# A change to a kernel

A Trainium2 kernel in Tile for eight cores. Each change is traced through the code before it is run; then its result is given, and at the end why.

## The inputs

From the reference program:

~~~python
kernel_name = 'mk_xattn_ffn_d2_seqx_r4_b1f57e'
~~~

The reference program's inputs, by name, type and shape, before any split over the cores:

~~~text
x: bfloat16 [16, 128, 256]
ctx_1024: bfloat16 [16, 128, 256]
L0_xattn_Wq: bfloat16 [256, 256]
L0_xattn_Wkv: bfloat16 [256, 512]
L0_xattn_Wout: bfloat16 [256, 256]
L0_ffn_clip_x: bfloat16 [1]
L0_ffn_clip_down: bfloat16 [1]
L0_ffn_w_gate: bfloat16 [704, 256]
L0_ffn_w_up: bfloat16 [704, 256]
L0_ffn_w_down: bfloat16 [256, 704]
L1_xattn_igate_kernel: bfloat16 [768, 4]
L1_xattn_igate_bias: bfloat16 [4]
L1_xattn_fgate_kernel: bfloat16 [768, 4]
L1_xattn_fgate_bias: bfloat16 [4]
L1_xattn_rms_scale: bfloat16 [64]
L1_ffn_gate_w: bfloat16 [256, 8]
L1_ffn_w1: bfloat16 [8, 256, 1024]
L1_ffn_w3: bfloat16 [8, 256, 1024]
L1_ffn_w2: bfloat16 [8, 1024, 256]
~~~

## The kernel

This version passes the check below. Parts that the changes do not touch are left out, as marked.

~~~python
from contextlib import ExitStack
from concourse import bass, mybir
import concourse.tile as tile
from concourse.dve_ops import TENSOR_MUL_SAT
from concourse.kernels.custom_comms.operand import DstId, remote_transfer
from concourse.libnrt import TRN2_NUM_CORES_PER_NODE, PhysicalAddress, get_dma_mask_from_physical, logical_to_physical_core_id
F32 = mybir.dt.float32
BF = mybir.dt.bfloat16
F16 = mybir.dt.float16
I32 = mybir.dt.int32
U32 = mybir.dt.uint32
ACT = mybir.ActivationFunctionType
ALU = mybir.AluOpType
AX = mybir.AxisListType
P = 128
RG = [list(range(8))]
R16 = 1536.0
ARMS = 2 * TRN2_NUM_CORES_PER_NODE
def route(arm):
    first = arm.logical - arm.logical % 8
    phys = [logical_to_physical_core_id(first + r, arm.node_id_4 & 1, trn_type="TRN2") for r in range(8)]
    return arm.logical % 8, phys[0], [get_dma_mask_from_physical(p, phys[0]) for p in phys]
def input_shard_spec():
    b = (("core_a", "core_b", "hbm"), None, None)
    return {"x": b, "ctx_1024": b}
def kernel(tc, ins, outs):
    nc = tc.nc
    with ExitStack() as st:
        _body(tc, nc, ins, outs, st)
def _body(tc, nc, ins, outs, st):
    V, S, G, T, SY = nc.vector, nc.scalar, nc.gpsimd, nc.tensor, nc.sync
    big = st.enter_context(tc.sbuf_pool(name="big", bufs=1))
    kp = st.enter_context(tc.sbuf_pool(name="kp", bufs=1))
    sm = st.enter_context(tc.sbuf_pool(name="sm", bufs=1))
    front = ExitStack()
    con = front.enter_context(tc.sbuf_pool(name="con", bufs=1))
# ... lines 37 to 39 left out
    slots = {}
    consts = {}
    def const(en, v):
        if (en, v) not in consts:
            r = en.alloc_register(f"c{v}")
            en.reg_mov(r, v)
            consts[en, v] = r
        return consts[en, v]
    S.preload_act_table_set("natural_log_exp_and_others")
    x = con.tile([P, 2, 256], BF, name="x")
    SY.dma_start(out=x[:], in_=x_d.rearrange("b p d -> p b d"))
    cx = con.tile([P, 2, 256], BF, name="cx")
    S.dma_start(out=cx[:], in_=c_d.rearrange("b p d -> p b d"))
    wkv = con.tile([P, 2, 512], BF, name="wkv")
    SY.dma_start(out=wkv[:], in_=ins["L0_xattn_Wkv"].rearrange("(k p) n -> p k n", p=P))
    wq = con.tile([P, 2, 256], BF, name="wq")
    SY.dma_start(out=wq[:], in_=ins["L0_xattn_Wq"].rearrange("(k p) n -> p k n", p=P))
    wnat = []
    for i, nm in enumerate(("L0_ffn_w_gate", "L0_ffn_w_up")):
        t = con.tile([P, 6, 256], BF, name=f"wn{i}")
# ... lines 60 to 63 left out
    wdn = con.tile([P, 2, 704], BF, name="wdn")
    SY.dma_start(out=wdn[:], in_=ins["L0_ffn_w_down"].rearrange("(k p) n -> p k n", p=P))
    wo = con.tile([P, 2, 256], BF, name="wo")
    SY.dma_start(out=wo[:], in_=ins["L0_xattn_Wout"].rearrange("(k p) n -> p k n", p=P))
    clip = con.tile([P, 2], BF, name="clip")
    SY.dma_start(out=clip[:, 0:1], in_=ins["L0_ffn_clip_x"][:].unsqueeze(0).to_broadcast([P, 1]))
    SY.dma_start(out=clip[:, 1:2], in_=ins["L0_ffn_clip_down"][:].unsqueeze(0).to_broadcast([P, 1]))
    gk = con.tile([P, 2, 6, 4], BF, name="gk")
    SY.dma_start(out=gk[:, 0], in_=ins["L1_xattn_igate_kernel"].rearrange("(k p) h -> p k h", p=P))
    SY.dma_start(out=gk[:, 1], in_=ins["L1_xattn_fgate_kernel"].rearrange("(k p) h -> p k h", p=P))
    gb = con.tile([8, 2], BF, name="gb")
# ... lines 75 to 77 left out
    rms = con.tile([P, 64], BF, name="rms")
    SY.dma_start(out=rms[:], in_=ins["L1_xattn_rms_scale"][:].unsqueeze(0).to_broadcast([P, 64]))
    gw = con.tile([P, 2, 8], BF, name="gw")
    SY.dma_start(out=gw[:], in_=ins["L1_ffn_gate_w"].rearrange("(k p) e -> p k e", p=P))
    moe_w = []
    for e in range(8):
        moe_w.append((
            big.tile([P, 2, 1024], BF, name=f"w1_{e}"),
            big.tile([P, 2, 1024], BF, name=f"w3_{e}"),
            big.tile([P, 8, 256], BF, name=f"w2_{e}"),
# ... lines 88 to 94 left out
    def moe_load(n, after=None):
        for _ in range(min(n, len(moe_q))):
            t, src = moe_q.pop(0)
            d = SY.dma_start(out=t[:], in_=src)
            if after is not None:
                tc.add_manual_dep(d.ins, after.ins.name, mybir.DependencyInfo(mybir.DependencyClass.Sync, mybir.DependencyReason.DATA), reason="pace")
                after = None
            elif last[0] is not None:
                tc.add_manual_dep(d.ins, last[0].ins.name, mybir.DependencyInfo(mybir.DependencyClass.NoSync, mybir.DependencyReason.DATA), reason="order")
            last[0] = d
    moe_load(4)
    zer = kp.tile([P, 512], BF, name="zer")
    V.memset(zer[:], 0.0)
    idb = kp.tile([P, P], BF, name="idb")
    G.memset(idb[:], 0.0)
    G.affine_select(out=idb[:], in_=idb[:], pattern=[[-1, P]], compare_op=ALU.not_equal, fill=1.0, base=0, channel_multiplier=1)
    idh = con.tile([P, P], F16, name="idh")
    G.tensor_copy(idh[:], idb[:])
    evn = con.tile([P, 2], F32, name="evn")
    G.memset(evn[:], 1.0)
    for q in range(4):
        r = slice(32 * q, 32 * q + 32)
        G.affine_select(out=evn[r, 0:1], in_=evn[r, 0:1], pattern=[[0, 1]], compare_op=ALU.is_ge, fill=0.0, base=15, channel_multiplier=-1)
        G.affine_select(out=evn[r, 1:2], in_=evn[r, 1:2], pattern=[[0, 1]], compare_op=ALU.is_ge, fill=0.0, base=-16, channel_multiplier=1)
    oh32 = con.tile([P, 8], BF, name="oh32")
    G.memset(oh32[:], 0.0)
    for q in range(4):
        r = slice(32 * q, 32 * q + 32)
        G.affine_select(out=oh32[r], in_=oh32[r], pattern=[[1, 8]], compare_op=ALU.not_equal, fill=1.0, base=0, channel_multiplier=-1)
    vau = con.tile([P, 2, 16, 17], F16, name="vau")
    G.memset(vau[:, :, :, 16:17], 1.0)
    mneg = []
    for q in range(4):
        t = con.tile([P, 2, 32], BF, name=f"mneg{q}")
        G.memset(t[:], 0.0)
        mneg.append(t)
    ones = con.tile([P, P], BF, name="ones")
    V.memset(ones[:], 1.0)
    onef = con.tile([P, P], F32, name="onef")
    V.memset(onef[:], 1.0)
    noh = con.tile([40, 8], BF, name="noh")
    G.tensor_scalar(out=noh[:], in0=oh32[0:40], scalar1=-1.0, scalar2=None, op0=ALU.mult)
    M2 = con.tile([40, P], BF, name="M2")
    G.memset(M2[:], 0.0)
    A2 = con.tile([40, P], BF, name="A2")
    G.memset(A2[:], 0.0)
    tri = con.tile([P, P], BF, name="tri")
    G.affine_select(out=tri[:], in_=ones[:], pattern=[[1, P]], compare_op=ALU.is_gt, fill=0.0, base=0, channel_multiplier=-1)
    neg = con.tile([P, 4, P], BF, name="neg")
    G.affine_select(out=neg[:], in_=zer[:].rearrange("p (a b) -> p a b", a=4), pattern=[[0, 4], [1, P]], compare_op=ALU.is_ge, fill=-1e30, base=0, channel_multiplier=-1)
    ioti = con.tile([P, 256], I32, name="ioti")
    G.iota(ioti[:], pattern=[[1, 256]], base=0, channel_multiplier=0)
    iob = kp.tile([P, 256], BF, name="iob")
    G.tensor_copy(iob[:], ioti[:])
    io8 = con.tile([P, 8], F32, name="io8")
    G.tensor_copy(io8[:], ioti[:, 0:8])
    idf = con.tile([P, P], F32, name="idf")
    G.tensor_copy(idf[:], idb[:])
    ots = [kp.tile([P, 2, 256], BF, name=f"ot{q}") for q in range(2)]
    ST1 = [kp.tile([P, 2, P], BF, name=f"ST1{e}") for e in range(8)]
    wm = []
    for i in range(2):
        t = sm.tile([P, 6], F32, name=f"wmx{i}")
        G.memset(t[64:128, 5:6], 1.0)
        wm.append(t)
    ln_t = {}
    def ln_bn(xin, b, tag):
        if tag not in ln_t:
            ln_t[tag] = (sm.tile([P, 2, 6], F32, name=f"st6{tag}"), sm.tile([P, 2, 2], F32, name=f"mv{tag}"), sm.tile([P, 2, 1], F32, name=f"lv{tag}"), sm.tile([P, 2, 1], F32, name=f"rs{tag}"))
        V.bn_stats(ln_t[tag][0][:, b], xin(b))
    def ln_ag(b, tag):
        V.bn_aggr(ln_t[tag][1][:, b], ln_t[tag][0][:, b])
    def ln_stats(xin, b, tag):
        ln_bn(xin, b, tag)
        ln_ag(b, tag)
    def ln_eps(bs, tag):
        st6, mv, lv, rs = ln_t[tag]
        V.tensor_scalar(out=lv[:, bs], in0=mv[:, bs, 1:2], scalar1=1e-5, scalar2=None, op0=ALU.add)
    def ln_rstd(bs, tag):
        st6, mv, lv, rs = ln_t[tag]
        S.activation(lv[:, bs], lv[:, bs], ACT.Ln)
        S.activation(rs[:, bs], lv[:, bs], ACT.Exp, scale=-0.5)
    def ln_apply(xin, dst, b, tag):
        st6, mv, lv, rs = ln_t[tag]
        V.tensor_scalar(out=dst[:, b], in0=xin(b), scalar1=mv[:, b, 0:1], scalar2=rs[:, b], op0=ALU.subtract, op1=ALU.mult)
    wT, sws, ivs, q16s = [], [], [], []
    for i in range(2):
        wT.append(con.tile([P, 2, 704], BF, name=f"wT{i}"))
        sws.append(sm.tile([P, 6], F32, name=f"sw{i}"))
        ivs.append(sm.tile([P, 6], F32, name=f"iv{i}"))
        q16s.append(con.tile([P, 6, 256], F16, name=f"q16{i}", tag=f"q16{i}"))
    dmx = sm.tile([P, 2], F32, name="dmx")
    dsc = sm.tile([P, 2], F32, name="dsc")
    div = sm.tile([P, 2], F32, name="div")
    d16 = con.tile([P, 2, 704], F16, name="d16", tag="d16")
    wdT = con.tile([P, 6, 256], BF, name="wdT")
    def w_reduce(i, part):
        lo, hi, n_p = ((0, 2, P), (2, 4, P), (4, 5, P), (5, 6, 64))[part]
        V.tensor_reduce(out=wm[i][:n_p, lo:hi], in_=wnat[i][:n_p, lo:hi], axis=AX.X, op=ALU.max, apply_absolute_value=True)
    def w_scale(i):
        V.tensor_scalar(out=sws[i][:], in0=wm[i][:], scalar1=1.0 / 127.0, scalar2=None, op0=ALU.mult)
        V.reciprocal(ivs[i][:], sws[i][:])
        for c in range(6):
            n_p = P if c < 5 else 64
            G.tensor_scalar(out=q16s[i][:n_p, c], in0=wnat[i][:n_p, c], scalar1=ivs[i][:n_p, c : c + 1], scalar2=R16, op0=ALU.mult, op1=ALU.add)
    def w_int(i):
        V.tensor_scalar(out=wnat[i][:, 0:5], in0=q16s[i][:, 0:5], scalar1=R16, scalar2=127.0, op0=ALU.subtract, op1=ALU.min)
        V.tensor_scalar(out=wnat[i][0:64, 5], in0=q16s[i][0:64, 5], scalar1=R16, scalar2=127.0, op0=ALU.subtract, op1=ALU.min)
    def d_reduce(k):
        V.tensor_reduce(out=dmx[:, k : k + 1], in_=wdn[:, k], axis=AX.X, op=ALU.max, apply_absolute_value=True)
    def d_scale():
        V.tensor_scalar(out=dsc[:], in0=dmx[:], scalar1=1.0 / 127.0, scalar2=None, op0=ALU.mult)
        V.reciprocal(div[:], dsc[:])
        for k in range(2):
            G.tensor_scalar(out=d16[:, k], in0=wdn[:, k], scalar1=div[:, k : k + 1], scalar2=R16, op0=ALU.mult, op1=ALU.add)
    def d_int():
        for k in range(2):
            V.tensor_scalar(out=wdn[:, k], in0=d16[:, k], scalar1=R16, scalar2=dsc[:, k : k + 1], op0=ALU.subtract, op1=ALU.mult)
    EN = mybir.EngineType
    cur = [None]
    def small(shape, dt, name):
        return cur[0].tile(shape, dt, name=name, tag="sml", bufs=2)
    def one(shape, dt, name):
        return cur[0].tile(shape, dt, name=name, tag="one", bufs=5)
    dum = [None]
    def warm(n):
        for _ in range(n):
            T.matmul(dum[0][:], lhsT=zer[:, 0:P], rhs=zer[:], start=True, stop=True)
    def act_copy(o, i):
        S.activation(o, i, ACT.Identity)
    def transposed(src, idt, dt, name, engines, by="k", alloc=one, out_dt=None):
        dst = [con.tile([P, 2, P], out_dt or dt, name=f"{name}{h}") for h in range(2)]
        for h in range(2):
            pt = alloc([P, 2, P], dt, f"p{name}{h}")
            for g in range(2):
                k, b = (h, g) if by == "k" else (g, h)
                T.transpose(pt[:, g], src[:, b, k * P : k * P + P], idt[:])
            engines[h](dst[h][:], pt[:])
        return dst
    def flat(t):
        return t[:].rearrange("p b n -> p (b n)")
    def w_transpose(i, k):
        pt = one([P, 704], BF, "ptw")
        for c in range(6):
            n_p = P if c < 5 else 64
            T.transpose(pt[:, c * P : c * P + n_p], wnat[i][:n_p, c, k * P : k * P + P], idb[:n_p, :n_p])
        S.activation(wT[i][:, k], pt[:], ACT.Identity)
    def d_transpose(g):
        pt = one([P, 3, 256], BF, "ptd")
        for c3 in range(3):
            c = 3 * g + c3
            n_p = P if c < 5 else 64
            for k in range(2):
                T.transpose(pt[:n_p, c3, k * P : k * P + P], wdn[:, k, c * P : c * P + n_p], idb[:])
        if g == 0:
            S.activation(wdT[:, 0:3], pt[:], ACT.Identity)
        else:
            S.activation(wdT[:, 3:5], pt[:, 0:2], ACT.Identity)
            S.activation(wdT[0:64, 5], pt[0:64, 2], ACT.Identity)
    psA = ExitStack()
    cur[0] = psA.enter_context(tc.psum_pool(name="psA", bufs=1))
    dum[0] = cur[0].tile([P, 512], F32, name="dumA")
    ordered = ExitStack()
    ordered.enter_context(tc.manual_schedule(engines={EN.PE, EN.DVE, EN.Activation}))
    if True:
# ... lines 260 to 262 left out
        warm(5)
        xb = lambda b: x[:, b]
        xn = con.tile([P, 2, 256], F16, name="xn")
        ln_stats(xb, 0, "a")
        ln_stats(xb, 1, "a")
        ln_eps(slice(0, 2), "a")
        cxT = transposed(cx, idb, BF, "cxT", (act_copy, V.tensor_copy))
        ln_rstd(slice(0, 2), "a")
        warm(2)
        kT = [con.tile([P, 2, 256], F16, name=f"kT{par}") for par in range(2)]
# ... lines 273 to 275 left out
        for t in range(2):
# ... lines 277 to 280 left out
            if t == 0:
                for par in range(2):
                    S.activation(kT[par][:, t], pk[:], ACT.Copy, scale=evn[:, par : par + 1])
        xnT = transposed(xn, idh, F16, "xnT", (V.tensor_copy, act_copy))
        for par in range(2):
            V.tensor_scalar(out=kT[par][:, 1], in0=pks[1][:], scalar1=evn[:, par : par + 1], scalar2=None, op0=ALU.mult)
        qT = [con.tile([P, 256], F16, name=f"qT{t}") for t in range(2)]
        for t in range(2):
            pq = one([P, 256], F32, "pq")
            for k in range(2):
                T.matmul(pq[:], lhsT=wq[:, k, t * P : t * P + P], rhs=flat(xnT[k]), start=(k == 0), stop=(k == 1))
            (act_copy if t == 0 else V.tensor_copy)(qT[t][:], pq[:])
        def v_proj(b):
            pv = small([P, 256], F32, "pv")
            for k in range(2):
                T.matmul(pv[:], lhsT=cxT[k][:, b], rhs=wkv[:, k, 256:512], start=(k == 0), stop=(k == 1))
            S.activation(vau[:, b, :, 0:16], pv[:].rearrange("p (h d) -> p h d", d=16), ACT.Identity)
        x1 = [con.tile([P, 256], F32, name=f"x1{b}") for b in range(2)]
        x1b = lambda b: x1[b][:]
        po_t = [None, None]
        def s_unit(b, g):
            bs = slice(b * P, b * P + P)
            r = slice(32 * g, 32 * g + 32)
            ps_s = one([P, 4, P], F32, "ps_s")
            for c in range(4):
                t, par = c // 2, c % 2
                T.matmul(ps_s[:, c], lhsT=qT[t][r, bs], rhs=kT[par][r, t, bs], start=True, stop=True)
            V.tensor_reduce(out=mneg[2 * b + g // 2][:, g % 2, 0:4], in_=ps_s[:], axis=AX.X, op=ALU.max, negate=True)
        def m_unit(b, u, cp):
            pm = small([P, P], BF, "pm")
            r2 = slice(64 * u, 64 * u + 64)
            T.transpose(pm[r2, :], mneg[2 * b + u][:].rearrange("p a c -> p (a c)"), idb[:])
            mT = wk.tile([P, P], BF, name="mT")
            cp(mT[r2, :], pm[r2, :])
            return mT
        class Unit:
            def __init__(self, b, g):
                self.b, self.r = slice(b * P, b * P + P), slice(32 * g, 32 * g + 32)
                self.ps = one([P, 4, P], F32, "ps_t")
                self.at = wk.tile([P, 4, P], F16, name="at", bufs=4)
            def score(self, c):
                t, par = c // 2, c % 2
                T.matmul(self.ps[:, c], lhsT=kT[par][self.r, t, self.b], rhs=qT[t][self.r, self.b], start=(c == 0), stop=False, skip_group_check=True)
            def shift(self, c, mT):
                T.matmul(self.ps[:, c], lhsT=oh32[self.r, c : c + 1].to_broadcast([32, P]), rhs=mT[self.r, :], start=False, stop=(c == 3), skip_group_check=True)
            def exp(self):
                S.activation(self.at[:], self.ps[:], ACT.Exp, scale=0.25)
        def scores(*us):
            for c in range(4):
                for u in us:
                    u.score(c)
        def shifts(mT, *us):
            for c in range(4):
                for u in us:
                    u.shift(c, mT)
        def av_unit(b, g, at):
            if g == 0:
                po_t[b] = small([P, 16, 17], F32, "po")
            for c in range(4):
                h = 8 * (c // 2) + 2 * g + c % 2
                T.matmul(po_t[b][:, h], lhsT=at[:, c], rhs=vau[:, b, h], start=True, stop=True)
        def o_norm(b):
            po = po_t[b]
            rc = sm.tile([P, 16, 1], F32, name=f"rc{b}")
            V.reciprocal(rc[:], po[:, :, 16:17])
            ob = wk.tile([P, 16, 16], F16, name="ob")
            V.tensor_tensor(out=ob[:], in0=po[:, :, 0:16], in1=rc[:].to_broadcast([P, 16, 16]), op=ALU.mult)
            return ob
        def o_T(b, ob, cp):
            pt = small([P, 2, P], F16, "pto")
            oT = con.tile([P, 2, P], F16, name=f"oT{b}")
            for k in range(2):
                T.transpose(pt[:, k], ob[:].rearrange("p h d -> p (h d)")[:, k * P : k * P + P], idh[:])
            cp(oT[:], pt[:])
            return oT
        def o_proj(b, oT):
            pw = small([P, 256], F32, "pw")
            for k in range(2):
                T.matmul(pw[:], lhsT=oT[:, k], rhs=wo[:, k], start=(k == 0), stop=(k == 1))
            V.tensor_tensor(out=x1[b][:], in0=x[:, b], in1=pw[:], op=ALU.add)
        h0 = con.tile([P, 2, 256], F32, name="h0")
        ext = sm.tile([P, 2, 2], F32, name="ext")
        G.memset(ext[:], 0.0)
        def extremes(b):
            V.tensor_reduce(out=ext[:, b, 0:1], in_=x1[b][:], axis=AX.X, op=ALU.max)
            V.tensor_reduce(out=ext[:, b, 1:2], in_=x1[b][:], axis=AX.X, op=ALU.min)
        sg = sm.tile([P, 2], F32, name="sg")
        sgr = sm.tile([1, 2, P], F32, name="sgr")
# ... lines 369 to 437 left out
        V.tensor_scalar(out=ext[:, 1], in0=ext[:, 1], scalar1=mvb[:, 1, 0:1], scalar2=rsb[:, 1], op0=ALU.subtract, op1=ALU.mult)
        V.tensor_reduce(out=ext[:, 0, 0:1], in_=h0[:, 0], axis=AX.X, op=ALU.max, apply_absolute_value=True)
        hm1 = sm.tile([P, 1], F32, name="hm01")
        V.tensor_reduce(out=hm1[:], in_=ext[:].rearrange("p a b -> p (a b)")[:, 0:4], axis=AX.X, op=ALU.max, apply_absolute_value=True)
        gp = con.tile([P, 6, 2, 40], BF, name="gp")
        G.memset(gp[:], 0.0)
        gbf = sm.tile([40, 1], F32, name="gbf")
# ... lines 445 to 458 left out
        lm0 = sm.tile([1, 1], F32, name="lm0")
        V.tensor_reduce(out=lm0[:], in_=pr0[:], axis=AX.X, op=ALU.max)
        gcx = sm.tile([40, P], F32, name="gcx")
        S.activation(gcx[:], pgx[:], ACT.Identity, bias=gbf[:])
        tc.keep_in_program_order(S.preload_act_table_set("silu_and_others"))
        V.tensor_scalar(out=sg[:], in0=sg[:], scalar1=1.0, scalar2=None, op0=ALU.add)
        V.reciprocal(sg[:], sg[:])
        for which in range(2):
# ... lines 467 to 475 left out
        def exchange(lm, which):
            gm = sm.tile([1, 8], F32, name=f"gm{which}")
# ... lines 478 to 483 left out
            s = sm.tile([P, 1], F32, name=f"s{which}")
            r = V.tensor_reduce(out=s[:], in_=pg[:], axis=AX.X, op=ALU.max)
            moe_load(5 if which == 0 else 24, after=r)
            iv = sm.tile([P, 1], F32, name=f"gi{which}")
            V.reciprocal(iv[:], s[:])
            return s, iv
        sx, ix = exchange(lm0, 0)
        xq = wk.tile([P, 2, 256], F16, name="xq16")
        sgu = sm.tile([P, 2, 6], F32, name="sgu")
        w_transpose(1, 1)
        V.tensor_scalar(out=xq[:], in0=h0[:], scalar1=ix[:], scalar2=R16, op0=ALU.mult, op1=ALU.add)
        V.tensor_scalar(out=xq[:], in0=xq[:], scalar1=R16 - 128.0, scalar2=R16 + 127.0, op0=ALU.max, op1=ALU.min)
        xqT = transposed(
            xq, idh, F16, "xqT",
            (lambda o, i: V.tensor_scalar(out=o, in0=i, scalar1=R16, scalar2=None, op0=ALU.subtract), lambda o, i: S.activation(o, i, ACT.Copy, bias=-R16)),
            out_dt=BF,
        )
        for i in range(2):
            V.tensor_scalar(out=sgu[:, i], in0=sws[i][:], scalar1=sx[:], scalar2=None, op0=ALU.mult)
        hh = con.tile([P, 6, 256], F32, name="hh")
        d_reduce(1)
        d_scale()
        hmc = sm.tile([P, 6], F32, name="hmc")
        V.memset(hmc[:], 0.0)
        for c in range(6):
            n_p = P if c < 5 else 64
            pgu = one([P, 2, 256], F32, "pgu")
            ga = wk.tile([P, 256], F32, name="ga")
# ... lines 512 to 515 left out
            if c == 5:
                V.tensor_reduce(out=hmc[:, 4:5], in_=hh[:, 4], axis=AX.X, op=ALU.max, apply_absolute_value=True)
            V.tensor_tensor(out=hh[:n_p, c], in0=ga[:n_p], in1=pgu[:n_p, 1], op=ALU.mult)
            if 0 < c < 5:
                V.tensor_reduce(out=hmc[:, c - 1 : c], in_=hh[:, c - 1], axis=AX.X, op=ALU.max, apply_absolute_value=True)
        V.tensor_reduce(out=hmc[:64, 5:6], in_=hh[:64, 5], axis=AX.X, op=ALU.max, apply_absolute_value=True)
        hm2 = sm.tile([P, 1], F32, name="hm2")
        V.tensor_tensor_reduce(out=hmc[:], in0=hmc[:], in1=sgu[:, 1], scale=1.0, scalar=0.0, op0=ALU.mult, op1=ALU.max, accum_out=hm2[:])
        warm(3)
        pr1 = small([1, P], F32, "pr")
        T.transpose(pr1[:], hm2[:], idf[:])
        lm1 = sm.tile([1, 1], F32, name="lm1")
        V.tensor_reduce(out=lm1[:], in_=pr1[:], axis=AX.X, op=ALU.max)
        d_int()
        warm(1)
# ... lines 531 to 533 left out
        rm1 = con.tile([P, 64], F32, name="rm1")
        G.tensor_scalar(out=rm1[:], in0=rms[:], scalar1=1.0, scalar2=None, op0=ALU.add)
        cau = con.tile([P, 2, 4, P], F16, name="cau")
        cxh = cx[:].rearrange("p b (h d) -> p b h d", d=64)
# ... lines 538 to 540 left out
        one8 = sm.tile([8, P], F32, name="one8")
# ... lines 542 to 544 left out
        oneh = sm.tile([P, 1], F16, name="oneh")
# ... lines 546 to 549 left out
        ngs = sm.tile([P, 8], F32, name="ngs")
        S.activation(ngs[:], pgs[:], ACT.Copy, scale=-1.0)
        sh, ih = exchange(lm1, 1)
        hA = con.tile([P, 3, 256], F16, name="hA", tag="q160")
        hB = con.tile([P, 3, 256], F16, name="hB", tag="d16")
        hq = con.tile([P, 6, 256], BF, name="hq", tag="q161")
        shu = sm.tile([P, 6], F32, name="shu")
        x2 = [con.tile([P, 256], F32, name=f"x2{b}") for b in range(2)]
        x2b = lambda b: x2[b][:]
        V.tensor_scalar(out=shu[:], in0=sgu[:, 1], scalar1=ih[:], scalar2=None, op0=ALU.mult)
        warm(6)
# ... lines 561 to 563 left out
        for c in range(3, 6):
            n_p = P if c < 5 else 64
            V.tensor_scalar(out=hB[:n_p, c - 3], in0=hh[:n_p, c], scalar1=shu[:n_p, c : c + 1], scalar2=R16, op0=ALU.mult, op1=ALU.add)
        cuts = ((hB[:, 0:2], hq[:, 3:5]), (hB[0:64, 2], hq[0:64, 5]))
        for t, o in cuts:
            V.tensor_scalar(out=t, in0=t, scalar1=R16 - 128.0, scalar2=R16 + 127.0, op0=ALU.max, op1=ALU.min)
        for t, o in cuts:
            V.tensor_scalar(out=o, in0=t, scalar1=R16, scalar2=None, op0=ALU.subtract)
        V.tensor_scalar(out=hA[:], in0=hA[:], scalar1=R16 - 128.0, scalar2=R16 + 127.0, op0=ALU.max, op1=ALU.min)
        V.tensor_scalar(out=hq[:, 0:3], in0=hA[:], scalar1=R16, scalar2=None, op0=ALU.subtract)
        pd = [one([P, 256], F32, "pd") for b in range(2)]
        for b, half in ((0, (3, 4, 5)), (1, (3, 4, 5)), (0, (0, 1, 2)), (1, (0, 1, 2))):
            for c in half:
                n_p = P if c < 5 else 64
                T.matmul(pd[b][:], lhsT=hq[:n_p, c, b * P : b * P + P], rhs=wdT[:n_p, c], start=(c == 3), stop=(c == 2))
        def ln_both(xin, tag):
            for b in range(2):
                ln_bn(xin, b, tag)
            for b in range(2):
                ln_ag(b, tag)
            ln_eps(slice(0, 2), tag)
            ln_rstd(slice(0, 2), tag)
        qn = con.tile([P, 2, 256], F16, name="qn")
        for b in range(2):
            V.scalar_tensor_tensor(out=x2[b][:], in0=pd[b][:], scalar=sh[:], in1=x1[b][:], op0=ALU.mult, op1=ALU.add)
        ln_both(x2b, "c")
        for b in range(2):
            ln_apply(x2b, qn, b, "c")
        pgt = small([40, P], F32, "pgt")
        T.matmul(pgt[:], lhsT=idf[0:40, 0:40], rhs=gcx[:], start=True, stop=False)
        pD = [one([P, 4, P], F32, f"pD{b}") for b in range(2)]
        for b in range(2):
            T.matmul(pD[b][:], lhsT=idb[:], rhs=neg[:], start=True, stop=False, skip_group_check=True)
        qnT = [con.tile([P, 2, P], F16, name=f"qnT{b}") for b in range(2)]
        warm(4)
        for b in range(2):
            pt = small([P, 2, P], F16, "pqn") if b == 0 else one([P, 2, P], F16, "pqn")
            for k in range(2):
                T.transpose(pt[:, k], qn[:, b, k * P : k * P + P], idh[:])
            (V.tensor_copy if b == 0 else act_copy)(qnT[b][:], pt[:])
        n = 0
        for b in range(2):
            for k in range(2):
                n += 1
                T.matmul(pgt[:], lhsT=gp[:, k, b], rhs=qnT[b][:, k], start=False, stop=(n == 4))
        pS = [one([P, 2, 2, P], F32, f"pS{par}") for par in range(2)]
        for b in range(2):
            for k in range(2):
                for par in range(2):
                    r = slice(64 * par, 64 * par + 64)
                    T.matmul(pS[par][:, b, k], lhsT=cxT[k][r, b], rhs=qnT[b][r, k], start=True, stop=True)
        ab = sm.tile([8, P], F32, name="ab")
        ig = sm.tile([8, P], F32, name="ig")
        S.activation(ab[:], pgt[0:8], ACT.Abs)
        lf = sm.tile([8, P], F32, name="lf")
        V.tensor_scalar(out=lf[:], in0=pgt[0:8], scalar1=0.0, scalar2=None, op0=ALU.min)
# ... lines 620 to 622 left out
        V.tensor_tensor(out=lf[:], in0=lf[:], in1=ab[:], op=ALU.subtract)
        Cc = sm.tile([8, P], F32, name="Cc")
        V.tensor_tensor_scan(out=Cc[:], data0=one8[:], data1=lf[:], initial=0.0, op0=ALU.mult, op1=ALU.add)
        aa = sm.tile([8, P], F32, name="aa")
        V.tensor_tensor(out=aa[:], in0=ig[:], in1=Cc[:], op=ALU.subtract)
        MM = sm.tile([8, P], F32, name="MM")
        V.tensor_tensor_scan(out=MM[:], data0=aa[:], data1=aa[:], initial=-3e38, op0=ALU.max, op1=ALU.max)
        G.tensor_copy(A2[0:8, :], aa[:])
        G.tensor_tensor(out=A2[32:40, :], in0=aa[:], in1=A2[0:8, :], op=ALU.subtract)
        warm(6)
        V.tensor_copy(M2[0:8, :], MM[:])
        V.tensor_tensor(out=M2[32:40, :], in0=MM[:], in1=M2[0:8, :], op=ALU.subtract)
        mt = sm.tile([8, P], F32, name="mt")
        V.tensor_tensor(out=mt[:], in0=Cc[:], in1=MM[:], op=ALU.add)
        _, mvc, _, rsc = ln_t["c"]
        nmc = sm.tile([P, 2, 1], F32, name="nmc")
        isc = sm.tile([P, 2, 1], F32, name="isc")
        V.scalar_tensor_tensor(out=nmc[:], in0=mvc[:, :, 0:1], scalar=-1.0, in1=rsc[:], op0=ALU.mult, op1=ALU.mult)
        V.reciprocal(isc[:], rsc[:])
        ngr = sm.tile([P, 2, 8], F32, name="ngr")
        ngm = sm.tile([P, 2, 8], F32, name="ngm")
        for t, by in ((ngr, rsc), (ngm, nmc)):
            for b in range(2):
                G.tensor_scalar(out=t[:, b], in0=ngs[:], scalar1=by[:, b], scalar2=None, op0=ALU.mult)
        dT = [con.tile([P, 4, P], F32, name=f"dT{b}") for b in range(2)]
        for b in range(2):
            T.matmul(pD[b][:], lhsT=A2[:], rhs=oh32[0:40, 4 * b : 4 * b + 4].unsqueeze(2).to_broadcast([40, 4, P]), start=False, stop=False, skip_group_check=True)
            for h in range(4):
                bh = 4 * b + h
                T.matmul(pD[b][:, h], lhsT=noh[:, bh : bh + 1].to_broadcast([40, P]), rhs=M2[:], start=False, stop=(h == 3), skip_group_check=True)
            S.activation(dT[b][:], pD[b][:], ACT.Exp)
        pT = small([P, 8], F32, "pT")
        T.transpose(pT[:], mt[:], idf[0:8, 0:8])
        em = sm.tile([P, 2, 4], F32, name="em")
        S.activation(em[:].rearrange("p b h -> p (b h)"), pT[:], ACT.Exp, scale=-1.0)
        warm(2)
        cT = [[con.tile([P, 2, P], F16, name=f"cT{b}{par}") for par in range(2)] for b in range(2)]
        pc = [one([P, 4, P], F32, f"pc{b}") for b in range(2)]
        V.tensor_scalar(out=em[:], in0=em[:], scalar1=1e-6, scalar2=None, op0=ALU.add)
        pnn = [small([P, 4], F32, "pnn") for b in range(2)]
        x3 = [kp.tile([P, 256], F32, name=f"x3{b}") for b in range(2)]
        x3b = lambda b: x3[b][:]
        sq = [wk.tile([P, 4, 64], F32, name=f"sq{b}", bufs=1) for b in range(2)]
        tt = [wk.tile([P, 4, 64], F32, name=f"tt{b}", bufs=1) for b in range(2)]
        nn = sm.tile([P, 2, 4], F32, name="nn")
        n2 = sm.tile([P, 2, 4], F32, name="n2")
        ms = [sm.tile([P, 4], F32, name=f"ms{b}") for b in range(2)]
        cf = [sm.tile([P, 4], F32, name=f"cf{b}") for b in range(2)]
        for b in range(2):
            for par in range(2):
                V.scalar_tensor_tensor(out=cT[b][par][:], in0=pS[par][:, b], scalar=0.125, in1=dT[b][:].rearrange("p (k r) t -> p k r t", r=2)[:, :, par], op0=ALU.mult, op1=ALU.mult)
            for par in range(2):
                for k in range(2):
                    h = 2 * k + par
                    T.matmul(pc[b][:, h], lhsT=cT[b][par][:, k], rhs=cau[:, b, h], start=True, stop=True)
                    T.matmul(pnn[b][:, h : h + 1], lhsT=cT[b][par][:, k], rhs=oneh[:], start=True, stop=True)
            S.activation(sq[b][:], pc[b][:, :, 0:64], ACT.Square)
        for b in range(2):
            V.scalar_tensor_tensor(out=nn[:, b], in0=pnn[b][:], scalar=1e-6, in1=em[:, b], op0=ALU.add, op1=ALU.max)
            V.tensor_reduce(out=ms[b][:], in_=sq[b][:], axis=AX.X, op=ALU.add)
            V.scalar_tensor_tensor(out=n2[:, b], in0=nn[:, b], scalar=64e-6, in1=nn[:, b], op0=ALU.mult, op1=ALU.mult)
            V.tensor_tensor(out=ms[b][:], in0=ms[b][:], in1=n2[:, b], op=ALU.add)
            S.activation(ms[b][:], ms[b][:], ACT.Ln, scale=1.0 / 64.0)
            S.activation(cf[b][:], ms[b][:], ACT.Exp, scale=-0.5)
        def x3_mul(b):
            V.tensor_tensor(out=tt[b][:], in0=pc[b][:, :, 64:128], in1=cf[b][:].unsqueeze(2).to_broadcast([P, 4, 64]), op=ALU.mult)
        warm(5)
        xs = con.tile([P, 2, 256], F16, name="xs")
        yT = [con.tile([P, 2, P], F16, name=f"yT{b}") for b in range(2)]
        pl = [None, None]
        for b in range(2):
            x3_mul(b)
            V.tensor_tensor(out=x3[b][:], in0=tt[b][:].rearrange("p h d -> p (h d)"), in1=x2[b][:], op=ALU.add)
            S.activation(xs[:, b], x3[b][:], ACT.Identity, scale=rsc[:, b], bias=nmc[:, b])
        ln_bn(x3b, 0, "d")
        for b in range(2):
            pt = one([P, 2, P], F16, f"pyT{b}")
            for k in range(2):
                T.transpose(pt[:, k], xs[:, b, k * P : k * P + P], idh[:])
            act_copy(yT[b][:], pt[:])
            pl[b] = one([P, 8], F32, f"pl{b}")
            for k in range(2):
                T.matmul(pl[b][:], lhsT=yT[b][:, k], rhs=gw[:, k], start=(k == 0), stop=(k == 1))
        ln_bn(x3b, 1, "d")
        ln_ag(0, "d")
        ln_ag(1, "d")
        ln_eps(slice(0, 2), "d")
        ln_rstd(slice(0, 2), "d")
        _, mvd, _, rsd = ln_t["d"]
        zb = sm.tile([P, 2, 8], F32, name="zb")
        z = sm.tile([P, 2, 8], F32, name="z")
        mx8 = sm.tile([P, 2, 8], F32, name="mx8")
        ix8 = sm.tile([P, 2, 8], U32, name="ix8")
        for b in range(2):
            V.tensor_tensor(out=zb[:, b], in0=ngm[:, b], in1=pl[b][:], op=ALU.add)
            V.scalar_tensor_tensor(out=z[:, b], in0=ngr[:, b], scalar=mvd[:, b, 0:1], in1=zb[:, b], op0=ALU.mult, op1=ALU.add)
            V.max(out=mx8[:, b], in_=z[:, b])
            V.max_index(out=ix8[:, b], in_max=mx8[:, b], in_values=z[:, b])
        nmr = sm.tile([P, 2, 1], F32, name="nmr")
        rr = sm.tile([P, 2, 1], F32, name="rr")
        G.tensor_scalar(out=nmr[:], in0=mvd[:, :, 0:1], scalar1=-1.0, scalar2=None, op0=ALU.mult)
        G.tensor_tensor(out=nmr[:], in0=nmr[:], in1=rsd[:], op=ALU.mult)
        G.tensor_tensor(out=rr[:], in0=rsd[:], in1=isc[:], op=ALU.mult)
        y = kp.tile([P, 2, 256], F16, name="y")
        for b in range(2):
            S.activation(y[:, b], x3[b][:], ACT.Identity, scale=rsd[:, b], bias=nmr[:, b])
        ixf = sm.tile([P, 2, 2], F32, name="ixf")
        V.tensor_copy(ixf[:], ix8[:, :, 0:2])
        oh = sm.tile([P, 2, 2, 8], F32, name="oh")
        V.tensor_tensor(out=oh[:], in0=io8[:].unsqueeze(1).unsqueeze(1).to_broadcast([P, 2, 2, 8]), in1=ixf[:].unsqueeze(3).to_broadcast([P, 2, 2, 8]), op=ALU.is_equal)
        mk = sm.tile([P, 2, 8], BF, name="mk")
        V.tensor_tensor(out=mk[:], in0=oh[:, :, 0], in1=oh[:, :, 1], op=ALU.add)
        dl = sm.tile([P, 2, 1], F32, name="dl")
        V.tensor_tensor(out=dl[:], in0=mx8[:, :, 1:2], in1=mx8[:, :, 0:1], op=ALU.subtract)
        V.tensor_tensor(out=dl[:], in0=dl[:], in1=rr[:], op=ALU.mult)
        S.activation(dl[:], dl[:], ACT.Exp)
        tc.keep_in_program_order(S.preload_act_table_set("silu_and_others"))
        warm(2)
        wa = sm.tile([P, 2, 2], F32, name="wa")
        wh = sm.tile([P, 2, 8], F16, name="wh")
# ... lines 743 to 746 left out
        T.matmul(pp[:, 0], lhsT=tri[:], rhs=mk[:, 0], start=True, stop=True)
        T.matmul(pp[:, 1], lhsT=tri[:], rhs=mk[:, 1], start=True, stop=False)
        T.matmul(pp[:, 1], lhsT=ones[:], rhs=mk[:, 0], start=False, stop=True)
        ni = sm.tile([1, 8], I32, name="ni")
        mi = sm.tile([1, 8], I32, name="mi")
        n1 = sm.tile([1, 8], F32, name="n1")
        V.tensor_scalar(out=ni[:], in0=pn[:], scalar1=1.0, scalar2=None, op0=ALU.max)
        V.tensor_scalar(out=n1[:], in0=pn[:], scalar1=128.0, scalar2=127.0, op0=ALU.is_gt, op1=ALU.mult)
        pos = sm.tile([P, 2, 8], F32, name="pos")
        V.scalar_tensor_tensor(out=pos[:], in0=pp[:], scalar=1.0, in1=mk[:], op0=ALU.add, op1=ALU.mult)
        V.tensor_scalar(out=pos[:], in0=pos[:], scalar1=-1.0, scalar2=None, op0=ALU.add)
        V.tensor_scalar(out=mi[:], in0=n1[:], scalar1=1.0, scalar2=None, op0=ALU.add)
        psA.close()
    front.close()
    wk = st.enter_context(tc.sbuf_pool(name="wk2", bufs=2))
    def shapes(en, src, name, dims):
        rv = [en.alloc_register(f"{name}{q}") for q in range(8)]
        one_, cs = const(en, 1), [(const(en, a), const(en, b)) for a, b in dims]
        en.load(rv, src[:])
        res = []
        for a, b in cs:
            slot = slots.get(en, 0)
            slots[en] = slot + 8
            regs = [en.shape_register(slot + q) for q in range(8)]
            for g in range(0, 8, 4):
                en.move_shape(regs[g : g + 4], [[(one_, rv[q]), (a, b), (one_, one_), (one_, one_)] for q in range(g, g + 4)])
            res.append(regs)
        return res
    rt, ra, rv = {}, {}, {}
    hTs = [wk.tile([P, 8, 256], BF, name=f"hT{q}", bufs=1) for q in range(2)]
    hT7 = wk.tile([P, 8, 256], BF, name="hT7", bufs=1)
    every = wk.tile([P, 7, 512], BF, name="every", bufs=1)
    ps = st.enter_context(tc.psum_pool(name="ps2", bufs=1))
    if True:
        acc = ps.tile([P, 2, 256], F32, name="acc")
        lastsel = [None]
        def select(e, en=G):
            Se = kp.tile([P, 2, 256], BF, name="Se", bufs=4)
            for b in range(2):
                lastsel[0] = en.tensor_scalar(out=Se[:, b], in0=iob[:], scalar1=pos[:, b, e : e + 1], scalar2=None, op0=ALU.is_equal)
            return Se
        def gather(e, Se):
            pg = ps.tile([P, 2, 256], F32, name="pg", tag="g", bufs=1)
            for k in range(2):
                for b in range(2):
                    T.matmul(pg[:, k].shape_from_register(rt["n"][e]), lhsT=y[:, b, k * P : k * P + P], rhs=Se[:, b].shape_from_register(rt["n"][e]), start=(b == 0), stop=(b == 1))
            return pg
        def gathered(e, pg):
            yg = kp.tile([P, 2, 256], BF, name="yg", bufs=2)
            V.tensor_copy(yg[:].shape_from_register(rv["n"][e]), pg[:].shape_from_register(rv["n"][e]))
            return yg
        def turn(e, Se):
            pt = ps.tile([P, 512], F32, name="pst", bufs=1)
            pb = pt[:, 0:256].bitcast(BF).rearrange("p (s b t) -> p s b t", s=2, b=2)
            for sb in range(2):
                for b in range(2):
                    T.matmul(pt[:, 256 + sb : 257 + sb], lhsT=Se[:, b, sb * P : sb * P + P], rhs=wh[:, b, e : e + 1], start=(b == 0), stop=(b == 1))
            for b in range(2):
                T.transpose(pb[:, 0, b], Se[:, b, 0:P], idb[:])
            for b in range(2):
                T.matmul(pb[:, 1, b].shape_from_register(rt["m"][e]), lhsT=Se[:, b, P : 2 * P], rhs=idb[:].shape_from_register(rt["m"][e]), is_transpose=True, start=True, stop=True)
            return pt, pb
        def turned(e, pt, pb):
            ST = wk.tile([P, 2, P], BF, name="ST", bufs=5)
            ws = wk.tile([P, 2], F32, name="ws", bufs=5)
            S.activation(ST[:], pb[:, 0], ACT.Copy)
            S.activation(ST1[e][:].shape_from_register(ra["m"][e]), pb[:, 1].shape_from_register(ra["m"][e]), ACT.Copy)
            S.activation(ws[:], pt[:, 256:258], ACT.Copy)
            return ST, ws
        def up(e, cp, yg, hT):
            pa = [ps.tile([P, 2, 256], F32, name=f"pa{i}", bufs=2) for i in range(2)]
# ... lines 818 to 822 left out
            sl = wk.tile([P, 2, 256], BF, name="sl")
# ... lines 824 to 832 left out
        def down(e, hT):
            po = ps.tile([P, 2, 256], F32, name="po2", tag="g", bufs=1)
            for d in range(2):
                for c in range(8):
                    T.matmul(po[:, d].shape_from_register(rt["n"][e]), lhsT=moe_w[e][2][:, c, d * P : d * P + P], rhs=hT[:, c].shape_from_register(rt["n"][e]), start=(c == 0), stop=(c == 7))
            return po
        def lower(e, po):
            S.activation(ots[e % 2][:].shape_from_register(ra["n"][e]), po[:].shape_from_register(ra["n"][e]), ACT.Copy)
        def back(e):
            ot = ots[e % 2]
            pt = ps.tile([P, 512], F32, name="pot", bufs=1)
            pb = pt[:, 0:256].bitcast(BF).rearrange("p (s d t) -> p s d t", s=2, d=2)
            for d in range(2):
                T.transpose(pb[:, 0, d], ot[:, d, 0:P], idb[:])
            for d in range(2):
                T.matmul(pb[:, 1, d].shape_from_register(rt["m"][e]), lhsT=ot[:, d, P : 2 * P], rhs=idb[:].shape_from_register(rt["m"][e]), is_transpose=True, start=True, stop=True)
            return pb
        def gated(e, ws, pb):
            oe = wk.tile([P, 2, 2, P], BF, name="oe", bufs=3)
            V.tensor_scalar(out=oe[:, 0], in0=pb[:, 0], scalar1=ws[:, 0:1], scalar2=None, op0=ALU.mult)
            V.tensor_scalar(out=oe[:, 1].shape_from_register(rv["m"][e]), in0=pb[:, 1].shape_from_register(rv["m"][e]), scalar1=ws[:, 1:2], scalar2=None, op0=ALU.mult)
            return oe
        def scatter(e, ST, oe):
            for b in range(2):
                T.matmul(acc[:, b], lhsT=ST[:, b], rhs=oe[:, 0].rearrange("p d t -> p (d t)"), start=False, stop=(e == 7), skip_group_check=True)
                T.matmul(acc[:, b].rearrange("p (d t) -> p d t", d=2).shape_from_register(rt["mm"][e]), lhsT=ST1[e][:, b], rhs=oe[:, 1].shape_from_register(rt["mm"][e]), start=False, stop=(e == 7), skip_group_check=True)
        def down_last(e, hT, between):
            po = ps.tile([P, 2, 2, P], F32, name="po3", tag="pa0", bufs=2)
            for c in range(8):
                if c in between:
                    between[c]()
                T.matmul(po[:, 0], lhsT=hT[:, c, 0:P], rhs=moe_w[e][2][:, c].rearrange("p (d t) -> p d t", d=2), start=(c == 0), stop=False, skip_group_check=True)
                T.matmul(po[:, 1].shape_from_register(rt["mm"][e]), lhsT=hT[:, c, P : 2 * P], rhs=moe_w[e][2][:, c].rearrange("p (d t) -> p d t", d=2).shape_from_register(rt["mm"][e]), start=False, stop=(c == 7), skip_group_check=True)
            return po
        Ses = {1: select(1), 2: select(2)}
        T.matmul(acc[:, 0], lhsT=idf[:], rhs=x3[0][:], start=True, stop=False, skip_group_check=True)
        (rt["n"],) = shapes(T, ni, "n", ((1, 1),))
        Se = select(0, V)
        (rv["n"],) = shapes(V, ni, "n", ((256, 2),))
        (ra["n"],) = shapes(S, ni, "n", ((256, 2),))
        yg = gathered(0, gather(0, Se))
        V.tensor_scalar(out=dl[:], in0=dl[:], scalar1=1.0, scalar2=None, op0=ALU.add)
        V.reciprocal(wa[:, :, 0:1], dl[:])
        V.tensor_scalar(out=wa[:, :, 1:2], in0=wa[:, :, 0:1], scalar1=-1.0, scalar2=1.0, op0=ALU.mult, op1=ALU.add)
        V.tensor_tensor(out=oh[:], in0=oh[:], in1=wa[:].unsqueeze(3).to_broadcast([P, 2, 2, 8]), op=ALU.mult)
        V.tensor_tensor(out=wh[:], in0=oh[:, :, 0], in1=oh[:, :, 1], op=ALU.add)
        rt["m"], rt["mm"] = shapes(T, mi, "m", ((1, 1), (128, 2)))
        STs, oes = {}, {}
        Ses[0] = Se
        for e in range(8):
            hT = hTs[e % 2] if e < 7 else hT7
            up(e, 0, yg, hT)
            if e < 5:
                Ses[e + 3] = select(e + 3)
            if e == 4:
                for t in (every, hT7):
                    d = G.memset(t[:], 0.0)
                    tc.add_manual_dep(d.ins, lastsel[0].ins.name, mybir.DependencyInfo(mybir.DependencyClass.NoSync, mybir.DependencyReason.DATA), reason="order")
            up(e, 1, yg, hT)
            if e == 0:
                (ra["m"],) = shapes(S, mi, "m", ((128, 2),))
            if e < 7:
                yg_n = gathered(e + 1, gather(e + 1, Ses[e + 1]))
            if e == 0:
                (rv["m"],) = shapes(V, mi, "m", ((128, 2),))
            if e > 1:
                oes[e - 2] = gated(e - 2, STs[e - 2][1], back(e - 2))
            tn = turn(e, Ses.pop(e))
            up(e, 2, yg, hT)
            if e > 0:
                lower(e - 1, down(e - 1, hTs[(e - 1) % 2]))
            up(e, 3, yg, hT)
            STs[e] = turned(e, *tn)
            if 1 < e < 7:
                scatter(e - 2, STs.pop(e - 2)[0], oes.pop(e - 2))
            yg = yg_n
        def finish_6():
            oes[6] = gated(6, STs[6][1], back(6))
        po = down_last(7, hT7, {1: finish_6, 3: lambda: scatter(5, STs[5][0], oes[5])})
        scatter(6, STs[6][0], oes[6])
        scatter(7, STs[7][0], gated(7, STs[7][1], po))
        yo = kp.tile([P, 2, 256], BF, name="yo")
        S.activation(yo[:, 0], acc[:, 0], ACT.Copy)
        V.tensor_tensor(out=yo[:, 1], in0=x3[1][:], in1=acc[:, 1], op=ALU.add)
    ordered.close()
    with tc.collective(replica_groups=RG, shared_outs=[every[:]], sems=7) as cc:
        for arm in tc.SwitchCoreId([mybir.EngineType.Pool], n=ARMS):
            me, to, masks = route(arm)
            if me == 0:
                cc.wait_entry_barrier(synchronizes=[every[:]])
                for r in range(1, 8):
                    cc.wait_inc(cc.sems[r - 1], masks[r].bit_count(), acquire=[every[:, r - 1]])
            else:
                pa = PhysicalAddress.from_phys(to)
                cc.remote_dma_fused([
# ... lines 928 to 940 left out
~~~

## The check

Each version is built for the chip and then run in the instruction-level simulator with its race detector on. The run must end, and the outputs must be finite and agree with the reference within bounds. A version can fail by a data race, a semaphore race, a deadlock, NaN or inf, wrong values, a read of memory that it has not written, or a refusal by the build. The simulator fills memory that was never written with NaN and refuses most reads of bytes that still belong to an earlier tile. Tile gives a tile its slot at its first write; tiles of one tag take their slots in the order in which the code first writes them, while other ready work may be reordered; a deadlock over slots is found when the kernel is built.

## Change 1, to the kernel above

~~~diff
--- before.py
+++ after.py
@@ -658,7 +658,6 @@
         warm(2)
         cT = [[con.tile([P, 2, P], F16, name=f"cT{b}{par}") for par in range(2)] for b in range(2)]
         pc = [one([P, 4, P], F32, f"pc{b}") for b in range(2)]
-        V.tensor_scalar(out=em[:], in0=em[:], scalar1=1e-6, scalar2=None, op0=ALU.add)
         pnn = [small([P, 4], F32, "pnn") for b in range(2)]
         x3 = [kp.tile([P, 256], F32, name=f"x3{b}") for b in range(2)]
         x3b = lambda b: x3[b][:]
@@ -677,6 +676,7 @@
                     T.matmul(pc[b][:, h], lhsT=cT[b][par][:, k], rhs=cau[:, b, h], start=True, stop=True)
                     T.matmul(pnn[b][:, h : h + 1], lhsT=cT[b][par][:, k], rhs=oneh[:], start=True, stop=True)
             S.activation(sq[b][:], pc[b][:, :, 0:64], ACT.Square)
+        V.tensor_scalar(out=em[:], in0=em[:], scalar1=1e-6, scalar2=None, op0=ALU.add)
         for b in range(2):
             V.scalar_tensor_tensor(out=nn[:, b], in0=pnn[b][:], scalar=1e-6, in1=em[:, b], op0=ALU.add, op1=ALU.max)
             V.tensor_reduce(out=ms[b][:], in_=sq[b][:], axis=AX.X, op=ALU.add)
@@ -699,25 +699,28 @@
             pt = one([P, 2, P], F16, f"pyT{b}")
             for k in range(2):
                 T.transpose(pt[:, k], xs[:, b, k * P : k * P + P], idh[:])
-            act_copy(yT[b][:], pt[:])
+            (V.tensor_copy if b == 0 else act_copy)(yT[b][:], pt[:])
             pl[b] = one([P, 8], F32, f"pl{b}")
             for k in range(2):
                 T.matmul(pl[b][:], lhsT=yT[b][:, k], rhs=gw[:, k], start=(k == 0), stop=(k == 1))
         ln_bn(x3b, 1, "d")
         ln_ag(0, "d")
-        ln_ag(1, "d")
-        ln_eps(slice(0, 2), "d")
-        ln_rstd(slice(0, 2), "d")
         _, mvd, _, rsd = ln_t["d"]
         zb = sm.tile([P, 2, 8], F32, name="zb")
         z = sm.tile([P, 2, 8], F32, name="z")
         mx8 = sm.tile([P, 2, 8], F32, name="mx8")
         ix8 = sm.tile([P, 2, 8], U32, name="ix8")
-        for b in range(2):
-            V.tensor_tensor(out=zb[:, b], in0=ngm[:, b], in1=pl[b][:], op=ALU.add)
-            V.scalar_tensor_tensor(out=z[:, b], in0=ngr[:, b], scalar=mvd[:, b, 0:1], in1=zb[:, b], op0=ALU.mult, op1=ALU.add)
-            V.max(out=mx8[:, b], in_=z[:, b])
-            V.max_index(out=ix8[:, b], in_max=mx8[:, b], in_values=z[:, b])
+        V.tensor_tensor(out=zb[:, 0], in0=ngm[:, 0], in1=pl[0][:], op=ALU.add)
+        ln_ag(1, "d")
+        V.scalar_tensor_tensor(out=z[:, 0], in0=ngr[:, 0], scalar=mvd[:, 0, 0:1], in1=zb[:, 0], op0=ALU.mult, op1=ALU.add)
+        ln_eps(slice(0, 2), "d")
+        ln_rstd(slice(0, 2), "d")
+        V.max(out=mx8[:, 0], in_=z[:, 0])
+        V.max_index(out=ix8[:, 0], in_max=mx8[:, 0], in_values=z[:, 0])
+        V.tensor_tensor(out=zb[:, 1], in0=ngm[:, 1], in1=pl[1][:], op=ALU.add)
+        V.scalar_tensor_tensor(out=z[:, 1], in0=ngr[:, 1], scalar=mvd[:, 1, 0:1], in1=zb[:, 1], op0=ALU.mult, op1=ALU.add)
+        V.max(out=mx8[:, 1], in_=z[:, 1])
+        V.max_index(out=ix8[:, 1], in_max=mx8[:, 1], in_values=z[:, 1])
         nmr = sm.tile([P, 2, 1], F32, name="nmr")
         rr = sm.tile([P, 2, 1], F32, name="rr")
         G.tensor_scalar(out=nmr[:], in0=mvd[:, :, 0:1], scalar1=-1.0, scalar2=None, op0=ALU.mult)
@@ -865,7 +868,6 @@
                 T.matmul(po[:, 1].shape_from_register(rt["mm"][e]), lhsT=hT[:, c, P : 2 * P], rhs=moe_w[e][2][:, c].rearrange("p (d t) -> p d t", d=2).shape_from_register(rt["mm"][e]), start=False, stop=(c == 7), skip_group_check=True)
             return po
         Ses = {1: select(1), 2: select(2)}
-        T.matmul(acc[:, 0], lhsT=idf[:], rhs=x3[0][:], start=True, stop=False, skip_group_check=True)
         (rt["n"],) = shapes(T, ni, "n", ((1, 1),))
         Se = select(0, V)
         (rv["n"],) = shapes(V, ni, "n", ((256, 2),))
@@ -895,6 +897,8 @@
                 yg_n = gathered(e + 1, gather(e + 1, Ses[e + 1]))
             if e == 0:
                 (rv["m"],) = shapes(V, mi, "m", ((128, 2),))
+            if e == 1:
+                T.matmul(acc[:, 0], lhsT=idf[:], rhs=x3[0][:], start=True, stop=False, skip_group_check=True)
             if e > 1:
                 oes[e - 2] = gated(e - 2, STs[e - 2][1], back(e - 2))
             tn = turn(e, Ses.pop(e))
@@ -908,7 +912,8 @@
             yg = yg_n
         def finish_6():
             oes[6] = gated(6, STs[6][1], back(6))
-        po = down_last(7, hT7, {1: finish_6, 3: lambda: scatter(5, STs[5][0], oes[5])})
+        po = down_last(7, hT7, {2: finish_6})
+        scatter(5, STs[5][0], oes[5])
         scatter(6, STs[6][0], oes[6])
         scatter(7, STs[7][0], gated(7, STs[7][1], po))
         yo = kp.tile([P, 2, 256], BF, name="yo")
~~~

### Trace

1. The diff, hunk by hunk.
 - a: the `em` add of 1e-6 moves on DVE from before `pnn` to after the loop that writes `cT`, `pc`, `pnn` and `sq`.
 - b: the `yT[0]` evacuation moves from ACT to DVE (PSUM tag "one", F16).
 - c: the `zb`/`z`/`mx8`/`ix8` loop is unrolled, with `ln_ag(1)`, `ln_eps` and `ln_rstd` placed among its operations.
 - d: the seed matmul into `acc[:, 0]` (operands `idf`, `x3[0]`) moves from before the expert loop to trip e = 1, after `gathered(2, ...)`.
 - e: `finish_6` moves from c = 1 to c = 2 of `down_last`; `scatter(5)` moves from c = 3 to after it.

2. Hunk a. `em` is written by `S.activation(em[:]..., ACT.Exp, scale=-1.0)` from `pT`. Its only printed readers are the add and then `V.scalar_tensor_tensor(out=nn[:, b], ... in1=em[:, b], ...)`. Does the add still precede both reads? It stands directly before `for b in range(2):`, ahead of nn 0 and nn 1. The tag "sml" holds `pT`, then `pnn` 0 and 1 in two slots. Reuse of `pT`'s slot depends on ACT's read of `pT`, not on the moved DVE add. Closed by the position of the add.

3. Hunk b. Is a DVE copy legal here? It reads F16 in PSUM and writes F16 in SBUF; the Trainium skill's PSUM page lets VectorE read PSUM in any dtype at element alignment. The DVE order is x3 for both b, `ln_bn(x3b, 0)`, copy `yT[0]`, `ln_bn(x3b, 1)`. The copy waits for PE's two transposes, which wait for `xs[:, 0]` on ACT, which waits for x3[0], earlier on DVE. There is no loop.

 Slots of "one" are five. The late sequence is pS0, pS1, pc0, pc1, pyT0, pl0, pyT1, pl1. Counting five back, pl1 follows pc0, whose last reader is `x3_mul(0)`, issued before any pyT. pyT1 follows pS1, read for `cT`. The new reader of pyT0 blocks nothing that it needs itself.

4. Hunk c. `z[:, 0]` reads `mvd[:, 0, 0:1]`, written by `ln_ag(0, "d")`, which stays ahead of it. `ln_eps(slice(0, 2))` reads both variances; `ln_ag(1)` now stands two DVE operations before it. Does `zb[:, 0]` at its new place wait in a circle? It needs pl0, which needs `yT[0]`, copied earlier on DVE. `zb[:, 1]` needs pl1, which needs ACT's copy of `yT[1]`; ACT reaches that before the `Ln` that waits on `ln_eps`. The `V.max` and `V.max_index` pairs each follow their own `z`. Sound.

5. Hunk d, accumulation bits. `acc` is 2 × 256 × 4 = 2048 B, one bank. The seed has `start=True`, and every `scatter` has `start=False`. The Trainium skill's PSUM page states that such a first matmul clears the bits of the whole bank on its quadrants. `acc[:, 1]` therefore depends on it too. The first scatter is `if 1 < e < 7: scatter(e - 2, ...)` at e = 2, after the seed at e = 1. PE keeps matmuls in order, so the sums are right. PSUM tags: acc 1, g 1, pst 1, pa0 2, pa1 2, pot 1, eight banks, unchanged.

6. Hunk d, operands. `x3[0]` is in `kp`, still open. `idf = con.tile([P, P], F32, name="idf")` is in `con`, which `front.close()` ends before `wk2` is opened. The old seed also read it after that close, but as the first expert-phase matmul on PE. Now trip 0 of the loop and half of trip 1 lie between. Which `wk2` tiles are first written in that span, and do they cover `idf`'s bytes?

7. `con` per partition up to `idf`, in code order: x 1024, cx 1024, wkv 2048, wq 1024, wn 2 × 3072, wdn 2816, wo 1024 give 15104. clip, gk, gb, rms and gw take about 320 with small ones rounded to 32 B. idh 256, evn 32, oh32 32, vau 1088, mneg 512, ones 256, onef 512, noh 32, M2 256, A2 256, tri 256, neg 1024, ioti 1024, io8 32 give 5568. `idf` then starts near 20992 and ends near 21504, subject to the left-out lines 75 to 77 and others.

8. `wk2`, taking over the space that `front` freed: hT0 and hT1 8192, hT7 4096, every 7168, total 19456. Then `sl` with two slots of 1024 reaches 21504, and then unseen lines or `ST` slots of 512. Under code-order packing from the same base, `idf` falls in the second `sl` slot. A shift by a few hundred bytes moves part of it into the next tile, such as `ST` slot 0. Each of these is first written in trip 0: `sl` slot 1 in `up(0, 1)`, `ST` slot 0 in `turned(0)`.

9. Can the new owner simply wait for `idf`? A tile's release depends on all its accessors, so `idf` is released only after the seed. PE, DVE and ACT are under `tc.manual_schedule`, so none may jump ahead. Run it: `up(0, 0)` uses pa slot 0 and sl slot 0. `up(0, 1)` uses pa slot 1, and its writer of sl slot 1 waits for the seed. `up(0, 2)` takes pa slot 0 again. `up(0, 3)` needs pa slot 1, still held by the readers of `up(0, 1)`. PE stops there, within trip 0. The seed is later on PE, at e = 1 after `up(1, 1)` and `gather(2)`. The wait closes on itself.

10. If `idf` lay in `ST` slot 0 instead, `turned(0)` on ACT would wait for the seed. ACT's `sl` work for e = 1 sits behind it, and PE needs more than the two pa slots: `up(0, 3)` holds one, `up(1, 0)` takes the other, and `up(1, 1)` needs the slot of `up(0, 3)`. Whether ACT reads that one before `turned(0)` is settled by the order `up(e, 3, ...)` then `STs[e] = turned(...)`; so this case might drain. But PE's `pst` bank is needed only at `turn(1)`, after the seed. This placement would therefore only stall, which corrects any claim that every overlap locks.

11. In the old order the seed preceded `gather(0)`, hence all of `up(0, ...)`; `idf` was free before the first `sl` write. That is the difference the move makes.

12. Hunk e. `oe` has three slots: oe5, oe6 and oe7 live together; oe7 reuses that of oe4, read by `scatter(4)` at e = 6. `ST` has five slots, so 5, 6 and 7 fit. `back(6)` reads `ots[0]`, written by `lower(6, ...)` in trip 7. `stop` belongs to e = 7 alone. `po3` takes a pa0 slot freed by `up(7, ...)`. Nothing breaks.

13. Weighing. Hunks a, b, c and e hold. Hunk d keeps a reader of a `con` tile alive past the first writes of tiles in the reused space. With the computed bytes the second `sl` slot covers `idf`, and waiting on its release forms a cycle through PE's program order. If the release were instead fixed at the pool's close, the seed would read another tile's bytes. The exact base and a few bytes rest on left-out lines. The forecast is a deadlock over slots found by the build.

Verdict before the run: it deadlocks (chance of passing: 27 in 100).

### Result

The version deadlocked.

~~~text
concourse.bass_interp.DeadlockException: Deadlock detected!
Tile pa0_1265 (needed by I-1267, InstMatmult from kernel.py::825) is waiting for a slot of tag 'pa0' (without tag= or offset=, a tile's tag is its name) of pool 'ps2' (bufs=2); all of that tag's slots are held by pa0_1214, pa0_1230.
Tile Se_1404 (needed by I-1405, InstTensorScalarPtr from kernel.py::789) is waiting for a slot of tag 'Se' (without tag= or offset=, a tile's tag is its name) of pool 'kp' (bufs=4); all of that tag's slots are held by Se_1179, Se_1182, Se_1227, Se_1309.
If the tiles on a line above must be live at the same time, raise bufs= for their tag or give some of them another tag.
Core 0, ins I-1167, BassTilePoolBoundary (release boundary of pool con) from kernel.py::763 deadlocked waiting for instruction I-1332, InstMatmult from kernel.py::901 to complete in instruction I-1167
Core 0, ins I-1168, BassTilePoolBoundary (alloc boundary of pool wk2) from kernel.py::764 deadlocked waiting for instruction I-1167, BassTilePoolBoundary (release boundary of pool con) from kernel.py::763 to complete in instruction I-1168
Core 0, ins I-1225, InstActivation from kernel.py::827 deadlocked waiting for instruction I-1168, BassTilePoolBoundary (alloc boundary of pool wk2) from kernel.py::764 to complete in instruction I-1225
Core 0, ins I-1226, InstCustomDveAnt from kernel.py::828 deadlocked waiting for instruction I-1168, BassTilePoolBoundary (alloc boundary of pool wk2) from kernel.py::764 to complete in instruction I-1226
Core 0, ins I-1226, InstCustomDveAnt from kernel.py::828 deadlocked waiting for instruction I-1225, InstActivation from kernel.py::827 to complete in instruction I-1226
Core 0, ins I-1241, InstActivation from kernel.py::827 deadlocked waiting for instruction I-1168, BassTilePoolBoundary (alloc boundary of pool wk2) from kernel.py::764 to complete in instruction I-1241
[cut]
~~~

## Trying a fix

Step 9 found the cycle, one `up` late and through one slot. I-1167, `con`'s release, waits for seed I-1332, reading `idf`; I-1168, all `wk2`, waits behind it, so I-1225 and I-1241 hold `pa0_1214` and `pa0_1230` from `pa0_1265`. `idf` must outlive `con`; `kp` does.

~~~diff
--- before.py
+++ after.py
@@ -149,5 +149,5 @@
     io8 = con.tile([P, 8], F32, name="io8")
     G.tensor_copy(io8[:], ioti[:, 0:8])
-    idf = con.tile([P, P], F32, name="idf")
+    idf = kp.tile([P, P], F32, name="idf")
     G.tensor_copy(idf[:], idb[:])
     ots = [kp.tile([P, 2, 256], BF, name=f"ot{q}") for q in range(2)]
~~~

With `idf` in `kp`, no printed reader of `con` remains after `front.close()`, so `wk2` opens without the seed and PE can reach it at e = 1. The 512 bytes per partition move from `con` to `kp`, so the front phase keeps its total; the later phase has room from `con`. `Se_1404` should drain once `turn(1)` runs. The remaining risk is a left-out late reader or a fault that the deadlock hid in the other hunks. Chance of passing: 90 in 100.

The patched version passed the check.

The run confirms that a longer-lived `idf` removes the deadlock, and with it the stall of `Se_1404`; the patched version was not run on a chip. The patch cures the fault and keeps the whole change. The price is that 512 bytes per partition stay held through the expert phase. That I-1225 and I-1241 hold the `pa0` tiles is a guess at left-out lines. The other hunks passed together, none tested alone.

## Why change 1 failed

The rule comes from the message: the release boundary of a closed pool waits for the last use of its tiles, here the seed's read of `idf`, and by default the pool opened in its space waits for that release as a whole. `tc.manual_schedule` fixes PE's order, so a seed behind the matmuls of `up` cannot run first. Before the change the seed stood ahead of `gather(0)` and all of `up`, so `con` could be released before PE needed anything from `wk2`.

The build stops while the instructions are being ordered, so no program exists and nothing reaches a chip.

The trace in hindsight. Steps 6 and 9 decided it: a late reader of a `con` tile, fixed PE order and two `pa0` slots. The link was wrong: byte overlap, where the message shows whole-pool boundaries.

Step 9: "`up(0, 0)` uses pa slot 0 and sl slot 0" is told as if it drained; its ACT instruction is likely among those that wait. "`up(0, 2)` takes pa slot 0 again" is then false, and "PE stops there", at `up(0, 3)`, is one call late, since the third `pa0` tile already waits. Step 10: "would therefore only stall" does not hold, since the wait is on the whole pool and not on where in it `idf` lies.

The byte totals of steps 7 and 8 recount correctly but rested on left-out lines and decide nothing. The patched version's pass answers step 13's trust in the other hunks for this check only.

To carry over. When a use of a tile stands or moves past its pool's close, check whether anything that must come before that use in a fixed engine order needs a tile of the pool opened in that space: the message shows the new pool as a whole waiting for the last use of the closed pool's tiles, and it names no tile addresses.
